# A change to a kernel

A Trainium2 kernel in raw Bass. Each change is traced through the code before it is run; then its result is given, and at the end why.

## The inputs

From the reference program:

~~~python
kernel_name = 'mk_flamingo_gated_d4_seqx_r8_5a9088'
~~~

The reference program's inputs, by name, type and shape:

~~~text
x: float32 [4, 512, 128]
ctx_1024: float32 [4, 77, 128]
mask_Bx1x1xS2_bk0: bool [4, 1, 1, 77]
mask_BxSxS2_bf0: bool [4, 512, 77]
g_xattn: float32 [4]
g_ffn: float32 [4]
L0_xattn_Wq: float32 [128, 128]
L0_xattn_bq: float32 [128]
L0_xattn_Wk: float32 [128, 128]
L0_xattn_bk: float32 [128]
L0_xattn_Wv: float32 [128, 128]
L0_xattn_bv: float32 [128]
L0_xattn_Wo: float32 [128, 128]
L0_xattn_bo: float32 [128]
L0_ffn_w1s: float32 [128, 512]
L0_ffn_w2s: float32 [128, 512]
L0_ffn_w3s: float32 [512, 128]
L0_ffn_W1: float32 [8, 128, 512]
L0_ffn_W2: float32 [8, 128, 512]
L0_ffn_W3: float32 [8, 512, 128]
L0_ffn_Wg: float32 [128, 8]
L1_xattn_Wq: float32 [128, 128]
L1_xattn_Wk: float32 [128, 128]
L1_xattn_Wv: float32 [128, 128]
L1_xattn_Wo: float32 [128, 128]
L1_xattn_rel_bias: float32 [16, 32]
L1_ffn_router_DE: float32 [128, 8]
L1_ffn_w1_eDF: float32 [8, 128, 352]
L1_ffn_w3_eDF: float32 [8, 128, 352]
L1_ffn_w2_eFD: float32 [8, 352, 128]
L1_ffn_ws1_DF: float32 [128, 352]
L1_ffn_ws3_DF: float32 [128, 352]
L1_ffn_ws2_FD: float32 [352, 128]
L2_xattn_wQ_w: float32 [1024, 128]
L2_xattn_wQ_b: float32 [1024]
L2_xattn_wK_w: float32 [1024, 128]
L2_xattn_wK_b: float32 [1024]
L2_xattn_wV_w: float32 [1024, 128]
L2_xattn_wV_b: float32 [1024]
L2_xattn_wOut_w: float32 [128, 1024]
L2_xattn_wOut_b: float32 [128]
L2_ffn_W_exp: float32 [128, 512]
L2_ffn_b_exp: float32 [512]
L2_ffn_up_weights: float32 [9, 256, 2, 2]
L2_ffn_up_bias: float32 [512]
L2_ffn_down_weights: float32 [9, 256, 2, 2]
L2_ffn_W_con: float32 [512, 128]
L2_ffn_b_con: float32 [128]
L2_ffn_down_bias: float32 [128]
L3_xattn_Wq: float32 [128, 128]
L3_xattn_Wkv: float32 [256, 128]
L3_xattn_Wout: float32 [128, 128]
L3_ffn_router_w: float32 [128, 16]
L3_ffn_gate_w: float32 [16, 128, 128]
L3_ffn_up_w: float32 [16, 128, 128]
L3_ffn_down_w: float32 [16, 128, 128]
~~~

## The kernel

This version passes the check below. Parts that the changes do not touch are left out, as marked.

~~~python
import numpy as np
import concourse.bass as bass
from concourse import mybir
from contextlib import ExitStack
P = 128
B, S, SK, D = 4, 512, 77, 128
TOKENS = B * S
TILES = TOKENS // P
QT = S // P
GROUPS = TILES // 4
BK = B * SK
HG = 8
UW = HG * SK
CHUNKS = tuple(min(c, UW - P) for c in range(0, UW, P))
NC = len(CHUNKS)
# ... lines 16 to 18 left out
BUCKETS = 32
# ... lines 20 to 24 left out
STAGES = 9
HID = 512
BIG_ROW = -(2.0 ** 100)
MASKED_L2 = -1e4
def relative_buckets():
    rp = np.arange(DELTAS) - (S - 1)
    half = BUCKETS // 2
# ... lines 32 to 37 left out
def shape_constants():
    c = {}
    c["ident"] = np.eye(P, dtype=np.float32)
    for name, hd in (("heads8", 8), ("heads16", 16)):
        n = P // hd
        c[name] = (np.arange(P)[:, None] // hd == np.arange(n)[None, :]).astype(np.float32)
# ... lines 44 to 51 stand in the diff
    inv = (np.float32(1.0) / np.power(np.float32(10000.0), j / np.float32(16))).astype(np.float32)
    freq = np.arange(S, dtype=np.float32)[None, :] * inv[:, None]
# ... lines 54 to 68 left out
def flamingo_kernel(nc, d, out):
    f32, bf16, i32, u8 = mybir.dt.float32, mybir.dt.bfloat16, mybir.dt.int32, mybir.dt.uint8
    ALU, ACT, AX = mybir.AluOpType, mybir.ActivationFunctionType, mybir.AxisListType
    ds = bass.ds
    ctx = ExitStack()
    with ctx:
        ctx.enter_context(nc.allow_non_contiguous_dma(reason="small vectors and Toeplitz rows"))
        def sb(name, cols, dt=f32, parts=P):
            return ctx.enter_context(nc.sbuf_tensor(name, [parts, cols], dt))
# ... lines 78 to 81 left out
        region_a = sb("region_a", 9 * 1024 + 9 * 512)
        region_b = sb("region_b", 9 * 704 + 9 * 384)
        region_c = sb("region_c", 4 * 16 * SK)
        keys = sb("keys", B * 16 * SK)
# ... lines 86 to 89 left out
        ones_bf = sb("ones_bf", P, bf16)
        ones_row = sb("ones_row", P, parts=1)
# ... lines 92 to 98 stand in the diff
        wo = sb("wo", D)
        wqs = sb("wqs", D)
# ... lines 101 to 107 stand in the diff
        tile_mv = [sb(f"tile_mv{s}", 2) for s in range(2)]
# ... lines 109 to 115 left out
        xin = [sb(f"xin{s}", D) for s in range(2)]
        xnT = [sb(f"xnT{s}", D) for s in range(2)]
        qT = [sb(f"qT{s}", D) for s in range(2)]
# ... lines 119 to 125 left out
        outT = sb("outT", D)
        bucket_hot = xn_all[0:BUCKETS, 0:DELTAS]
# ... lines 128 to 135 stand in the diff
        masked2 = sb("masked2", 1)
        stepped = sb("stepped", 8)
        router_w = sb("router_w", 16)
        hid = [sb(f"hid{s}", HID) for s in range(2)]
        hidT = [sb(f"hidT{s}", HID) for s in range(2)]
# ... lines 141 to 143 left out
        NR = TILES * 16
        region_r = sb("region_r", 10 * NR)
# ... lines 146 to 154 left out
        digits = sb("digits", ROUTED_TILES[3])
# ... lines 156 to 169 stand in the diff
            "rel_stored", "bias_first", "bias_loaded", "reloaded", "xn_ready", "xnT_psum", "xnT_sbuf", "qT_psum",
            "qT_sbuf", "rope_step", "scores_psum", "scores_prep", "row_max_done", "scores_shifted", "probs_ready",
            "probs_inverted", "probs_scaled", "probsT_psum", "probsT_sbuf", "out_psum", "out_inverted", "out_scaled",
            "outT_psum", "outT_sbuf", "proj_psum", "x_new", "stats_done", "mask2_copied", "dve_chain", "pool_chain",
# ... lines 174 to 181 stand in the diff
        gathered = [sem(f"gathered{g}") for g in range(GROUPS)]
# ... lines 183 to 192 left out
        ENGINES = 5
# ... lines 194 to 197 left out
        FFN = {0: dict(E=8, F=HID, act=ACT.Gelu), 1: dict(E=8, F=352, act=ACT.Silu),
# ... lines 199 to 224 left out
        totals, at = {k: 0 for k in s}, []
        totals |= {"xin_pairs": 0, "y_pairs": 0}
        for kind, l, part in phases:
            at.append(dict(totals))
            if kind == "attention":
# ... lines 230 to 240 left out
                for k in ("scores_psum", "row_max_done", "probs_ready", "probsT_psum", "probsT_sbuf"):
                    totals[k] += units
                if l < 2:
# ... lines 244 to 249 stand in the diff
                    totals["mask2_copied"] += TILES
                if l == 3:
                    totals["rope_step"] += 2 * TILES
            if kind == "router":
                totals["xn_ready"] += TILES
                totals["xnT_psum"] += GROUPS
# ... lines 256 to 261 stand in the diff
                for k in ("up_psum", "hid_ready") + (("act_ready",) if kind != "dense" else ()):
                    totals[k] += jobs
# ... lines 264 to 284 left out
        hidT_all = region_c[:, 0:4096]
# ... lines 286 to 289 left out
        ffn_out = {0: y_out, 1: y_out, 3: wide[4:6]}
# ... lines 291 to 305 stand in the diff
            F, E = FFN[l]["F"], FFN[l]["E"]
# ... lines 307 to 327 left out
        out_loads = [
# ... lines 329 to 331 left out
        x_loads = [(x[:, g * 512:(g + 1) * 512].rearrange("p (t e) -> p t e", e=D),
# ... lines 333 to 343 stand in the diff
        def tables(E):
# ... lines 345 to 352 left out
            3: [(router_w[:, :], d["L3_ffn_router_w"])] + tables(16)}
# ... lines 354 to 359 stand in the diff
            3: []}
        next_experts = {
            0: expert_loads(1, ("L1_ffn_ws1_DF", "L1_ffn_ws3_DF", "L1_ffn_ws2_FD"),
# ... lines 363 to 372 stand in the diff
        def ranks_at(l, c, whole):
# ... lines 374 to 388 left out
        def _(sp):
# ... lines 390 to 399 left out
            for no, (kind, l, sub) in enumerate(phases):
# ... lines 401 to 433 left out
                if kind == "dense":
                    for dst, src in ((rope_cos, d["rope_cos"]), (rope_sin, d["rope_sin"])):
                        sp.dma_start(dst, src).then_inc(s["tables_loaded"], 16)
                    sp.wait_ge(s["tables_loaded"], 32)
                if kind == "keys" and l == 1:
                    sp.wait_ge(s["rel_stored"], 16)
                    for q in range(QT):
                        if q == QT - 1:
                            sp.wait_ge(s["down_moved"], 1)
# ... lines 443 to 470 stand in the diff
                    if l == 0:
# ... lines 472 to 509 left out
        def by_head(ap):
            return ap.rearrange("p (a h k) -> p a h k", a=2, k=SK)
# ... lines 512 to 515 left out
        OUT, MIX = 6, 7
        @block.tensor
        def _(pe):
            mm, tr = nc.tensor.matmul, nc.tensor.transpose
            def keys_phase(l, z):
# ... lines 521 to 527 left out
                if l == 3:
                    mm(bank(1, 0, BK), wks[:, :], ctxT[:, :], start=True, stop=True).then_inc(s["kv_psum"], 1)
                pe.wait_ge(s["repeated"], REPEATED[l] + 1)
                for b in range(B):
                    if b >= 2:
                        pe.wait_ge(s["v_taken"], V_TAKEN[l] + b - 1)
                    for c in range(NC):
                        o = 2 * BANK + (b % 2) * 2 * BANK + c * D
                        last = mm(psum[:, o:o + D], repeated[:, b * UW + CHUNKS[c]:b * UW + CHUNKS[c] + P], wv[:, :], start=True, stop=True)
# ... lines 537 to 544 stand in the diff
                    mm(bank(7, 0, DELTAS - BANK, parts=16), rel_T[:, :], bucket_hot[:, BANK:DELTAS], start=True, stop=True)\
                        .then_inc(s["rel_psum"], 1)
# ... lines 547 to 579 stand in the diff
                def normalised(t, k):
                    pe.wait_ge(s["xn_ready"], z["xn_ready"] + t + 1)
                    tr(bank(MIX, 0, D), xin[k][:, :], ident[:, :]).then_inc(s["xnT_psum"], 1)
# ... lines 583 to 590 left out
                def score(t, h, k, kt, first_two):
# ... lines 592 to 599 left out
                    q = (xnT if l == 2 else qT)[kt]
                    b = t // QT
# ... lines 602 to 613 stand in the diff
                    ready = "probs_scaled" if l == 2 else "probs_ready"
# ... lines 615 to 620 left out
                def attend(t, h, k, first_tile):
# ... lines 622 to 624 left out
                    if h == 0 and not first_tile:
                        if l == 2:
# ... lines 627 to 641 stand in the diff
                                      start=i == 0, stop=i == NC - 1)
                    if h == units - 1:
                        last.then_inc(s["proj_psum" if l == 2 else "out_psum"], 1)
# ... lines 645 to 647 left out
                def project(t):
                    pe.wait_ge(s["outT_sbuf"], z["outT_sbuf"] + t + 1)
# ... lines 650 to 658 stand in the diff
                def queries_read(t):
# ... lines 660 to 760 left out
                    up, down = shared_steps("router", 0, l, z)
# ... lines 762 to 771 left out
            def shared_steps(kind, part, l, z):
                F, E = FFN[l]["F"], FFN[l]["E"]
                cs = chunks(F)
                C = len(cs)
                groups = group_range(kind, part)
                def up(g, c):
                    j = (g - groups[0]) * C + c
                    c0, cn = cs[c]
# ... lines 780 to 789 left out
                def down(g):
                    n = g - groups[0]
                    pe.wait_ge(s["hid_ready"], z["hid_ready"] + (n + 1) * C)
                    if n >= 2:
# ... lines 794 to 806 stand in the diff
                up, down = shared_steps(kind, part, l, z)
                groups = group_range(kind, part)
# ... lines 809 to 814 left out
            def routed_phase(l, z):
                F, U = FFN[l]["F"], UNIT[l]
                n = ROUTED_TILES[l] // U
                C = len(chunks(F))
# ... lines 819 to 880 left out
        def _(act):
            run = nc.scalar.activation
            for dst, src in x_loads:
                act.dma_start(dst, src).then_inc(s["x_loaded"], 16)
            for dst, src in out_loads:
# ... lines 886 to 897 stand in the diff
                run(repeated.rearrange("p (b h k) -> p b h k", b=B, k=SK),
                    ctxT[:, :].rearrange("p (b h k) -> p b h k", b=B, h=1).to_broadcast([P, B, HG, SK]), ACT.Copy).then_inc(s["repeated"], 1)
# ... lines 900 to 908 left out
                for h in range(n):
                    run(keys[:, 0:B * n * SK].rearrange("p (b h k) -> p b h k", b=B, k=SK)[:, B // 2:, h, :],
                        kT[:, B // 2 * SK:].rearrange("p (b k) -> p b k", k=SK), ACT.Copy, scale=sel[:, h:h + 1])
# ... lines 912 to 919 stand in the diff
                units = ATT[l]["units"]
                def normalised(t, k):
                    act.wait_ge(s["xnT_psum"], z["xnT_psum"] + t + 1)
                    run(xnT[k][:, :], bank(MIX, 0, D), ACT.Copy).then_inc(s["xnT_sbuf"], 1)
# ... lines 924 to 931 left out
                def exps(t, h, k):
# ... lines 933 to 939 left out
                    for i in range(HG):
                        sums = {"accum_out": row_sum[k][:, i:i + 1]} if l == 2 else {}
                        last = run(P_SLOTS[l][k][:, i * SK:(i + 1) * SK], bank(2 * (k % 2) + i // 4, (i % 4) * SK, (i % 4 + 1) * SK), ACT.Exp,
                                   bias=row_max[k][:, i:i + 1], **sums)
# ... lines 944 to 1007 left out
            def shared_phase(kind, part, l, z):
# ... lines 1009 to 1011 left out
                for g in groups:
                    for c, (c0, cn) in enumerate(cs):
# ... lines 1014 to 1017 left out
                        bias = {"bias": up_col[:, c:c + 1]} if kind == "dense" else {}
                        run(hidT_all[0:cn, h:h + 512], bank(j % 2, parts=cn), FFN[l]["act"], **bias)\
                            .then_inc(s["hid_ready" if kind == "dense" else "act_ready"], 1)
            def routed_phase(l, z):
                F, U = FFN[l]["F"], UNIT[l]
# ... lines 1023 to 1067 left out
        def _(dve):
            tt, copy = nc.vector.tensor_tensor, nc.vector.tensor_copy
            links = [0]
            def link(instruction):
                links[0] += 1
                instruction.then_inc(s["dve_chain"], 1)
                dve.wait_ge(s["dve_chain"], links[0])
# ... lines 1075 to 1078 left out
            nc.vector.memset(minus_half[:, :], -0.5)
# ... lines 1080 to 1087 stand in the diff
            def tile_stats(t, k, n):
                if not (isinstance(n, int) and n < 2):
                    dve.wait_ge(s["rstd_ready"], n - 1)
                step_over(2 * k)
                nc.vector.bn_stats(tile_bn[k][:, :], x_tile(t)).then_inc(s["stats_done"], 1)
                dve.wait_ge(s["stats_done"], n + 1)
                step_over(2 * k + 1)
                nc.vector.bn_aggr(tile_mv[k][:, :], tile_bn[k][:, :]).then_inc(s["mean_var_done"], 1)
# ... lines 1096 to 1107 left out
            def stats_phase(l, sub):
# ... lines 1109 to 1112 left out
                    last = nc.vector.bn_aggr(mean_var[:, 2 * t:2 * t + 2], stats[:, 6 * t:6 * t + 6])
# ... lines 1114 to 1144 stand in the diff
                    dve.wait_ge(s["values_in"], 16 * len(value_loads))
                    copy(earlier[:, :], earlier_f[:, :])
# ... lines 1147 to 1167 left out
                for b in range(B):
                    if b % 2 == 0:
                        key_blocks(b // 2)
                    dve.wait_ge(s["kv_psum"], z["kv_psum"] + (2 if l == 3 else 1) + b + 1)
                    o = 2 * BANK + (b % 2) * 2 * BANK
                    from_v = psum[:, o:o + NC * D].rearrange("p (c u h w) -> p u c h w", c=NC, u=units, w=hd)
                    for u in range(units):
# ... lines 1175 to 1186 stand in the diff
                    place = P_SLOTS[l][p]
                    dve.wait_ge(s["scores_psum"], z["scores_psum"] + u + 1)
                    src = scores(k)
                    if l == 2:
# ... lines 1191 to 1195 left out
                        nc.vector.copy_predicated(src, m, c).then_inc(s["scores_prep"], 1)
                        dve.wait_ge(s["scores_prep"], z["scores_prep"] + u + 1)
# ... lines 1198 to 1200 left out
                        return
# ... lines 1202 to 1210 stand in the diff
                    nc.vector.reduce_max(row_max[p][:, :].rearrange("p (a h) -> p a h", a=2), src, AX.X).then_inc(s["row_max_done"], 1)
                    dve.wait_ge(s["row_max_done"], z["row_max_done"] + u + 1)
                    tt(by_head(place), src, over_keys(row_max[p][:, :]), ALU.subtract).then_inc(s["scores_shifted"], 1)
# ... lines 1214 to 1224 left out
                def scale_out(t, k):
# ... lines 1226 to 1233 left out
                    tt(out_n[k][:, :].rearrange("p (h w) -> p h w", w=w - 1), o[:, :, 0:w - 1],
                       inv.to_broadcast([P, units * HG, w - 1]), ALU.mult).then_inc(s["out_scaled"], 1)
# ... lines 1236 to 1241 stand in the diff
                    if l == 3:
# ... lines 1243 to 1249 left out
                def body(i):
                    for k in range(2):
                        t = 2 * i + k
                        early = isinstance(t, int)
# ... lines 1254 to 1302 left out
            def router_phase(l, z):
# ... lines 1304 to 1310 left out
                    return ap[:, 0:W].rearrange("p (e t) -> p t e", t=TILES)
# ... lines 1312 to 1318 stand in the diff
                first_best(r["logit"], r["hot1"], E)
                link(copy(r_m["m1"][:, :], r_m["m3"][:, :]))
                copy(r_bf[0][:, 0:W], r["hot1"][:, 0:W]).then_inc(s["hots_ready"], 1)
                if l == 3:
                    tt(te(r["prob"]), te(r["logit"]), r_m["m1"][:, :].rearrange("p (t e) -> p t e", e=1)
                       .to_broadcast([P, TILES, E]), ALU.subtract).then_inc(s["softmax_done"], 1)
# ... lines 1325 to 1374 left out
                if l < 2:
                    C = len(chunks(FFN[l]["F"]))
                    cn = chunks(FFN[l]["F"])[-1][1]
# ... lines 1378 to 1381 left out
                    x_group = x[:, 0:512]
                    nc.vector.scalar_tensor_tensor(x_group, bank(6), tanh_g[:, 4 + l:5 + l], x_group, ALU.mult, ALU.add)\
                        .then_inc(s["x_new"], 1)
            def shared_phase(kind, part, l, z):
                cs = chunks(FFN[l]["F"])
                C = len(cs)
                groups = group_range(kind, part)
                def new_x(g):
# ... lines 1390 to 1395 stand in the diff
                        dve.wait_ge(s["x_new"], z["x_new"] + n + 1)
# ... lines 1397 to 1475 left out
        def _(pool):
# ... lines 1477 to 1479 left out
            def link(instruction):
                links[0] += 1
                instruction.then_inc(s["pool_chain"], 1)
                pool.wait_ge(s["pool_chain"], links[0])
# ... lines 1484 to 1514 left out
            def up_butterfly():
# ... lines 1516 to 1527 left out
                def half_stage(n, a):
# ... lines 1529 to 1538 left out
                    def half(buf, which):
# ... lines 1540 to 1558 left out
                nc.gpsimd.tensor_scalar(tile_var[k][:, :], tile_mv[k][:, 1:2], EPS, None, ALU.add).then_inc(s["var_ready"], 1)
                pool.wait_ge(s["var_ready"], z["rstd_ready"] + t + 1)
                tt(rstd[:, ds(t, 1)], tile_var[k][:, :], minus_half[:, 0:1], ALU.pow).then_inc(s["rstd_ready"], 1)
            for no, (kind, l, sub) in enumerate(phases):
# ... lines 1563 to 1565 left out
                if kind == "stats" or (kind == "keys" and l != 3):
                    pool.wait_ge(s["mean_var_done"], z["mean_var_done"] + 1)
# ... lines 1568 to 1570 left out
                elif kind == "routed" and l == 0:
                    load(region_c[:, 0:HID], d["L2_ffn_W_conT"])
                    result = region_c[:, 4096:4096 + HID]
# ... lines 1574 to 1585 stand in the diff
                        for k in range(2):
# ... lines 1587 to 1592 stand in the diff
                            pool.wait_ge(s["scores_prep"], z["scores_prep"] + 2 * (t - 1))
                        nc.gpsimd.tensor_copy(mask2_tile[k][:, :], mask2[:, ds(t * SK, SK)]).then_inc(s["mask2_copied"], 1)
# ... lines 1595 to 1660 left out
    halves = _np.arange(D).reshape(8, 2, 8)[:, ::-1, :].reshape(D)
# ... lines 1662 to 1678 left out
~~~

## The check

Each version is built for the chip and then run in the instruction-level simulator with its race detector on. The run must end, and the outputs must be finite and agree with the reference within bounds. A version can fail by a data race, a semaphore race, a deadlock, NaN or inf, wrong values, a read of memory that it has not written, or a refusal by the build. The simulator fills memory that was never written with NaN and refuses most reads of bytes that still belong to an earlier tile.

## Change 1, to the kernel above

~~~diff
--- before.py
+++ after.py
@@ -44,8 +44,6 @@
     row = np.arange(P)[:, None] + np.array(CHUNKS)[None, :]
     seen = np.array([0] + [c + P for c in CHUNKS[:-1]])[None, :]
     c["row_head"] = ((row[:, :, None] // SK == np.arange(HG)) & (row >= seen)[:, :, None]).astype(np.float32).reshape(P, NC * HG)
-    half, chunk, h = np.ogrid[0:P, 0:8, 0:16]
-    c["half_head"] = ((h == 2 * chunk + half // 64)).astype(np.float32).reshape(P, 8 * 16)
     c["earlier"] = (np.arange(P)[:, None] < np.arange(P)[None, :]).astype(np.float32)
     c["bucket_hot"] = (np.arange(BUCKETS)[:, None] == relative_buckets()[None, ::-1]).astype(np.float32)
     j = np.arange(0, 16, 2, dtype=np.float32)
@@ -92,7 +90,6 @@
         heads8 = sb("heads8", 16)
         heads16 = sb("heads16", 8)
         row_head = sb("row_head", NC * HG)
-        half_head = sb("half_head", 8 * 16)
         wq = sb("wq", D)
         wk = sb("wk", D)
         wv = sb("wv", D)
@@ -101,7 +98,7 @@
         wks = sb("wks", D)
         cols = sb("cols", 4)
         colk2 = sb("colk2", 24)
-        brow = sb("brow", 5 * D, parts=1)
+        brow = sb("brow", 2 * D, parts=1)
         gates_in = sb("gates_in", 8)
         tanh_g = sb("tanh_g", 8)
         tile_bn = [sb(f"tile_bn{s}", 6) for s in range(2)]
@@ -128,8 +125,8 @@
         rel_by_delta = xn_all[0:16, DELTAS:2 * DELTAS]
         rope_cos, rope_sin = xn_all[:, 0:S], xn_all[:, S:2 * S]
         rel_T = sb("rel_T", 16, parts=BUCKETS)
-        mask1_raw = sb("mask1_raw", BK, u8, parts=1)
-        mask1_row = sb("mask1_row", BK, bf16, parts=1)
+        mask1_raw = sb("mask1_raw", BK, u8)
+        bias_x = sb("bias_x", D)
         mask2 = sb("mask2", TILES * SK, u8)
         mask2_tile = [sb(f"mask2_tile{s}", SK, u8) for s in range(2)]
         up_col = sb("up_col", 4)
@@ -156,14 +153,12 @@
         up_fold = sb("up_fold", 2 * HID)
         down_fold = region_a[:, 9 * 1536 - HID:]
         zeros = y_out[0]
-        q_bias = region_r[0:3, 0:B * 16 * SK // 2].bitcast(bf16)
         psum = ctx.enter_context(nc.psum_tensor("psum", [P, 8 * BANK], f32))
         def bank(n, a=0, b=BANK, parts=P):
             return psum[0:parts, n * BANK + a:n * BANK + b]
         sorted_in = [nc.dram_tensor(f"sorted_in{c}", (CHOICE_TILES[3] * P, D), f32).ap() for c in range(2)]
         sorted_out = {l: [nc.dram_tensor(f"sorted_out{l}_{c}", (n * P, D), f32).ap() for c in range(CHOICES[l])]
                       for l, n in CHOICE_TILES.items()}
-        vw_dram = nc.dram_tensor("vw_dram", (B, 2, UW, D), f32).ap()
         rel_dram = nc.dram_tensor("rel_dram", (16, DELTAS), f32)
         s = {n: sem(n) for n in (
             "phase_done", "keys_in", "values_in", "queries_in", "outs_in", "buckets_in", "loaded_rest", "zeros_set", "slots_zeroed", "kv_psum", "kT_ready",
@@ -174,8 +169,8 @@
             "logits_psum", "rank_psum", "hots_ready", "pos_ready", "weights_ready", "scattered", "scattered_second", "up_psum",
             "act_ready", "hid_ready", "y_psum", "y_taken", "bfly_loaded", "stored",
             "v_taken", "down_moved", "repeated", "tables_loaded", "x_loaded", "experts_loaded", "rel_psum",
-            "rel_evac", "kv_evac_v", "kv_evac_a", "vw_zeroed", "rstd_ready", "var_ready", "mean_var_done",
-            "fold_psum", "q_bias_parts", "q_bias_loaded", "vw_stored", "vw_loaded", "gate_ready", "softmax_done",
+            "rel_evac", "v2_taken", "k2_taken", "wq_ones", "vw_taken_v", "vw_taken_a", "keys_taken_v", "keys_taken_a",  "rstd_ready", "var_ready", "mean_var_done",
+            "fold_psum", "bias_masked", "bv_ready", "tanh_ready", "x_biased", "vw_first", "vw_rest", "gate_ready", "softmax_done",
             "combined")}
         xin_loaded = [sem(f"xin_loaded{k}") for k in range(2)]
         bfly_weights = [sem(f"bfly_weights{k}") for k in range(2)]
@@ -244,6 +239,10 @@
                     totals["scores_shifted"] += units
                 if l in (1, 2):
                     totals["scores_prep"] += units
+                if l == 1:
+                    totals["bias_masked"] += TILES
+                if l == 0:
+                    totals["x_biased"] += TILES
                 if l == 2:
                     for k in ("probs_inverted", "probs_scaled"):
                         totals[k] += units
@@ -256,6 +255,8 @@
                 totals["xnT_sbuf"] += GROUPS
                 if l != 2:
                     totals["logits_psum"] += TILES
+                else:
+                    totals["x_biased"] += GROUPS
             if kind in ("shared", "dense") or (kind == "router" and l < 2):
                 groups = len(group_range(kind, part))
                 jobs = groups * len(chunks(FFN[l]["F"]))
@@ -291,15 +292,20 @@
         extra = {0: region_c[:, 0:2 * UW], 1: region_a[:, 6656:6656 + 2 * UW], 2: region_c[:, 0:2 * UW]}
         P_SLOTS = {l: [probs[0][:, :], probs[1][:, :], e[:, 0:UW], e[:, UW:2 * UW]] for l, e in extra.items()}
         P_SLOTS[3] = P_SLOTS[0][0:2]
-        r_bf_parts = hidT[0][:, 0:3 * BK // 2].bitcast(bf16)
         values = {0: region_b, 1: region_a[:, 8192:12288], 3: region_a}
         vw_keys = region_a[0:SK, 0:B * 16 * D]
         vw = region_b[:, 0:B * 2 * NC * D]
+        def vw_group(j):
+            b, g = j // 4, j % 4
+            return vw_keys.rearrange("p (b f i h e) -> p b f i h e", b=B, f=2, h=2, e=D)[:, b, g // 2, :, g % 2, :]
         repeated = region_r[:, 0:B * UW]
         wkT2, wvT2 = region_a[:, 8192:9216], region_a[:, 9216:10240]
         wq2, woT2 = region_a[:, 10240:11264], region_a[:, 11264:12288]
         kT2, vT2 = region_c[:, 0:8 * BK], region_c[:, 8 * BK:16 * BK]
         bias1 = region_c
+        bias1_masked = [region_a[:, 512 + k * 2 * UW:512 + (k + 1) * 2 * UW] for k in range(2)]
+        mask1_add = region_a[:, 512 + 4 * UW:512 + 4 * UW + BK]
+        dense_bias = [region_a[:, 12288 + k * D:12288 + (k + 1) * D] for k in range(2)]
         def rows(name):
             return d[name].rearrange("(a n) -> a n", a=1)
         def expert_loads(l, shared_names, names):
@@ -333,11 +339,9 @@
                     d["x"][g * 512:(g + 1) * 512, :].rearrange("(t p) e -> p t e", p=P)) for g in range(GROUPS)]
         rest_loads = expert_loads(0, ("L0_ffn_w1s", "L0_ffn_w2s", "L0_ffn_w3s"), ("L0_ffn_W1", "L0_ffn_W2", "L0_ffn_W3"))
         rest_loads += [
-            (half_head[:, :], d["half_head"]),
-            (mask1_raw[:, :], d["mask1"]),
+            (mask1_raw[:, :], d["mask1"].to_broadcast([P, BK])),
             (mask2[:, :].rearrange("p (t k) -> p t k", k=SK), d["mask2"].rearrange("(t p) k -> p t k", p=P)),
-            (brow[0:1, 2 * D:3 * D], rows("L2_xattn_wOut_b")), (brow[0:1, 3 * D:4 * D], rows("L2_ffn_b_con")),
-            (brow[0:1, 4 * D:5 * D], rows("L2_ffn_down_bias")),
+            (brow[0:1, D:2 * D], rows("L2_xattn_wOut_b")),
             (colk2[:, 0:8], d["L2_xattn_wQ_b"].rearrange("(c p) -> p c", p=P)),
             (colk2[:, 8:16], d["L2_xattn_wK_b"].rearrange("(c p) -> p c", p=P)),
             (colk2[:, 16:24], d["L2_xattn_wV_b"].rearrange("(c p) -> p c", p=P))]
@@ -354,6 +358,7 @@
         late_loads = {
             0: [(wq[:, :], d["L1_xattn_WqT"]), (wo[:, :], d["L1_xattn_WoT"])],
             1: [(wkT2, d["L2_xattn_WkT"]), (wvT2, d["L2_xattn_WvT"]),
+                (dense_bias[0], rows("L2_ffn_b_con").to_broadcast([P, D])), (dense_bias[1], rows("L2_ffn_down_bias").to_broadcast([P, D])),
                 (wq2.rearrange("p (c e) -> p c e", e=D), d["L2_xattn_wQ_w"].rearrange("(c p) e -> p c e", p=P)),
                 (woT2.rearrange("p (c e) -> p c e", e=D), d["L2_xattn_WoT"].rearrange("(c p) e -> p c e", p=P))],
             2: [(wq[:, :], d["L3_xattn_WqT"]), (wo[:, :], d["L3_xattn_WoT"]), (wqs[:, :], d["L3_xattn_WqT_swapped"])],
@@ -363,10 +368,7 @@
                             ("L1_ffn_w1_eDF", "L1_ffn_w3_eDF", "L1_ffn_w2_eFD")),
             1: [], 2: expert_loads(3, None, ("L3_ffn_gate_w", "L3_ffn_up_w", "L3_ffn_down_w")), 3: []}
         VJ = B
-        KV = {0: dict(kv_psum=0, kv_evac_v=0)}
-        KV[1] = dict(kv_psum=1 + VJ, kv_evac_v=0)
-        KV[2] = dict(kv_psum=2 * (1 + VJ), kv_evac_v=0)
-        KV[3] = dict(kv_psum=2 * (1 + VJ) + 16 + 1 + 16 + B * 4, kv_evac_v=16 + 1 + B * 4)
+        KV = {0: dict(kv_psum=0), 1: dict(kv_psum=1 + VJ), 2: dict(kv_psum=2 * (1 + VJ)), 3: dict(kv_psum=2 * (1 + VJ) + 48)}
         HOTS = {0: 0, 1: 1, 3: 2}
         def logits_at(l):
             return bank(4 if l < 2 else 0, 0, TILES * FFN[l]["E"])
@@ -443,28 +445,22 @@
                         src = bass.AP(rel_dram, q * P, [[1, P], [DELTAS, 16], [1, SK]])
                         sp.dma_start(bias1[:, q * 16 * SK:(q + 1) * 16 * SK].rearrange("p (h k) -> p h k", k=SK), src)\
                             .then_inc(s["bias_loaded" if q else "bias_first"], 16)
-                    sp.wait_ge(s["bias_first"], 16)
                 if kind == "keys" and l == 2:
-                    sp.wait_ge(s["q_bias_parts"], 1)
-                    for part in range(3):
-                        for b in range(B):
-                            at_b = part * BK + b * SK
-                            sp.dma_start(q_bias[part:part + 1, b * 16 * SK:(b + 1) * 16 * SK].rearrange("p (h k) -> p h k", k=SK),
-                                         r_bf_parts[0:16, at_b:at_b + SK]).then_inc(s["q_bias_loaded"], 16)
-                    for b in range(B):
-                        sp.wait_ge(s["kv_evac_v"], KV[2]["kv_evac_v"] + 17 + 4 * (b + 1))
-                        sp.dma_start(vw_dram[b].rearrange("u (h k) e -> k u h e", k=SK),
-                                     vw_keys.rearrange("p (b u h e) -> p b u h e", b=B, u=2, e=D)[:, b, :, :, :]).then_inc(s["vw_stored"], 16)
-                    sp.wait_ge(s["vw_stored"], 16 * B)
-                    sp.wait_ge(s["vw_zeroed"], 1)
-                    vw5 = vw.rearrange("p (b u c e) -> p b u c e", b=B, u=2, e=D)
-                    for b in range(B):
-                        for u in range(2):
-                            sp.dma_start(vw5[:, b, u, 0:NC - 1, :], vw_dram[b, u, 0:(NC - 1) * P, :].rearrange("(c p) e -> p c e", p=P))\
-                                .then_inc(s["vw_loaded"], 16)
-                        sp.dma_start(vw5[P - (UW - (NC - 1) * P):P, b, :, NC - 1, :], vw_dram[b, :, (NC - 1) * P:UW, :].rearrange("u p e -> p u e"))\
-                            .then_inc(s["vw_loaded"], 16)
-                    sp.wait_ge(s["q_bias_loaded"], 16 * 3 * B)
+                    sp.drain().then_inc(s["phase_done"], 1)
+                    from_keys = vw_keys.rearrange("p (b u h e) -> p b u h e", b=B, u=2, e=D)
+                    to_chunks = vw.rearrange("p (b u c e) -> p b u c e", b=B, u=2, e=D)
+                    for b0, b1 in ((0, 1), (1, B)):
+                        sp.wait_ge(s["vw_taken_v"], 2 * b1)
+                        sp.wait_ge(s["vw_taken_a"], 2 * b1)
+                        for h in range(HG):
+                            for c, r0 in enumerate(CHUNKS):
+                                lo = max(h * SK, c * P)
+                                hi = min((h + 1) * SK, (c + 1) * P)
+                                if lo < hi:
+                                    sp.dma_start(to_chunks[lo - r0:hi - r0, b0:b1, :, c, :], from_keys[lo - h * SK:hi - h * SK, b0:b1, :, h, :])\
+                                        .then_inc(s["vw_rest" if b0 else "vw_first"], 16)
+                    sp.wait_ge(s["phase_done"], ENGINES * (no + 1))
+                    continue
                 if kind == "routed":
                     U = UNIT[l]
                     n = ROUTED_TILES[l] // U
@@ -537,8 +533,9 @@
                     last.then_inc(s["kv_psum"], 1)
                 if l == 0:
                     pe.wait_ge(s["outs_in"], 16 * len(out_loads))
-                    mm(bank(1, 0, D, parts=1), cols[:, 2:3], wo[:, :], start=True, stop=False)
-                    mm(bank(1, 0, D, parts=1), ones_row[0:1, 0:1], brow[0:1, 0:D], start=False, stop=True).then_inc(s["rel_psum"], 1)
+                    pe.wait_ge(s["bv_ready"], 1)
+                    mm(bank(1, 0, D), qT[0][:, :], wo[:, :], start=True, stop=False)
+                    mm(bank(1, 0, D), ones_row[0:1, :], brow[0:1, 0:D], start=False, stop=True).then_inc(s["rel_psum"], 1)
                 if l == 0:
                     pe.wait_ge(s["buckets_in"], 16 * len(bucket_loads))
                     mm(bank(6, 0, BANK, parts=16), rel_T[:, :], bucket_hot[:, 0:BANK], start=True, stop=True).then_inc(s["rel_psum"], 1)
@@ -547,33 +544,33 @@
             def keys_phase2(z):
                 for j in range(16):
                     if j >= 8:
-                        pe.wait_ge(s["kv_evac_v"], z["kv_evac_v"] + j - 8 + 1)
-                    w, c = (wkT2, j) if j < 8 else (wvT2, j - 8)
+                        pe.wait_ge(s["v2_taken"], j - 8 + 1)
+                    w, c = (wvT2, j) if j < 8 else (wkT2, j - 8)
                     mm(bank(j % 8, 0, BK), w[:, c * P:(c + 1) * P], ctxT[:, :], start=True, stop=True).then_inc(s["kv_psum"], 1)
-                pe.wait_ge(s["kv_evac_v"], z["kv_evac_v"] + 17)
-                for c in range(8):
-                    last = mm(bank(0, 0, BK, parts=16), hid[1][:, c * 16:(c + 1) * 16], kT2[:, c * BK:(c + 1) * BK], start=c == 0, stop=c == 7)
-                last.then_inc(s["kv_psum"], 1)
-                pe.wait_ge(s["kv_evac_a"], 1)
                 for j in range(B * 4):
-                    if j >= 8:
-                        pe.wait_ge(s["kv_evac_v"], z["kv_evac_v"] + 17 + j - 8 + 1)
+                    if j < 8:
+                        pe.wait_ge(s["k2_taken"], j + 1)
+                    else:
+                        pe.wait_ge(s["vw_taken_a" if j % 2 else "vw_taken_v"], (j - 8) // 2 + 1)
                     b, g = j // 4, j % 4
                     for i in range(4):
                         h = 8 * (g // 2) + 2 * i + g % 2
                         rows_h = slice(64 * (h % 2), 64 * (h % 2) + 64)
-                        last = mm(bank(j % 8, i * D, (i + 1) * D, parts=SK),
-                                  vT2[rows_h, (h // 2) * BK + b * SK:(h // 2) * BK + (b + 1) * SK],
-                                  woT2[rows_h, (h // 2) * P:(h // 2 + 1) * P], start=True, stop=True)
+                        o = bank(j % 8, i * D, (i + 1) * D, parts=SK)
+                        if h == 0:
+                            mm(o, ones_row[0:1, 0:SK], brow[0:1, D:2 * D], start=True, stop=False)
+                        last = mm(o, vT2[rows_h, (h // 2) * BK + b * SK:(h // 2) * BK + (b + 1) * SK],
+                                  woT2[rows_h, (h // 2) * P:(h // 2 + 1) * P], start=h != 0, stop=True)
                     last.then_inc(s["kv_psum"], 1)
+                pe.wait_ge(s["wq_ones"], 1)
                 for h in range(16):
                     rows_h = slice(64 * (h % 2), 64 * (h % 2) + 64)
                     k_h = kT2[rows_h, (h // 2) * BK:(h // 2 + 1) * BK]
-                    if h >= 6:
-                        pe.wait_ge(s["kv_evac_a"], h - 4)
+                    if h < 8:
+                        pe.wait_ge(s["vw_taken_a" if h % 2 else "vw_taken_v"], (8 + h) // 2 + 1)
                     else:
-                        pe.wait_ge(s["kv_evac_v"], z["kv_evac_v"] + 17 + 10 + h + 1)
-                    mm(bank(2 + h % 6, 0, BK), wq2[rows_h, (h // 2) * P:(h // 2 + 1) * P], k_h, start=True, stop=True)\
+                        pe.wait_ge(s["keys_taken_a" if h % 2 else "keys_taken_v"], (h - 8) // 2 + 1)
+                    mm(bank(h % 8, 0, BK), wq2[rows_h, (h // 2) * P:(h // 2 + 1) * P], k_h, start=True, stop=True)\
                         .then_inc(s["kv_psum"], 1)
             def attention_phase(l, z):
                 units = ATT[l]["units"]
@@ -602,12 +599,7 @@
                     for half in range(2):
                         o = bank(2 * k + half, 0, UW // 2)
                         at_k = b * (units * UW) + h * UW + half * (UW // 2)
-                        last = mm(o, q[:, :], keys[:, ds(at_k, UW // 2)], start=True, stop=l in (0, 3))
-                        if l == 1:
-                            last = mm(o, ones_bf[0:1, :], mask1_row[0:1, ds(b * SK, SK)].rearrange("p (a k) -> p a k", a=1)
-                                      .to_broadcast([1, HG // 2, SK]), start=False, stop=True)
-                        if l == 2:
-                            last = mm(o, ones_bf[0:3, :], q_bias[:, ds(at_k, UW // 2)], start=False, stop=True)
+                        last = mm(o, q[:, :], keys[:, at_k:at_k + UW // 2], start=True, stop=True)
                     last.then_inc(s["scores_psum"], 1)
                 def transpose_probs(t, h, k, very_first):
                     u = t * units + h
@@ -627,15 +619,13 @@
                             pe.wait_ge(s["x_new"], z["x_new"] + t)
                         else:
                             pe.wait_ge(s["out_scaled"], z["out_scaled"] + t)
-                    if l == 2 and h == 0 and first_tile:
-                        pe.wait_ge(s["vw_loaded"], 16 * 3 * B)
-                    if l == 2 and h == 0:
-                        mm(bank(OUT, 0, D), ones_row[0:1, :], brow[0:1, 2 * D:3 * D], start=True, stop=False)
+                    if l == 2 and h == 0 and t in (0, QT):
+                        pe.wait_ge(s["vw_rest" if t else "vw_first"], 16 * 12)
                     for i in range(NC):
                         pT = probsT[k][:, i * P:(i + 1) * P]
                         if l == 2:
                             last = mm(bank(OUT, 0, D), pT, vw[:, ds(b * (2 * NC * D) + (h * NC + i) * D, D)],
-                                      start=False, stop=h == 1 and i == NC - 1)
+                                      start=h == 0 and i == 0, stop=h == 1 and i == NC - 1)
                         else:
                             w = HG * (HD[l] + 1)
                             last = mm(bank(OUT, h * w, (h + 1) * w), pT, values[l][:, ds(b * (units * NC * w) + (h * NC + i) * w, w)],
@@ -650,9 +640,7 @@
                     o = bank(OUT, 256, 256 + D) if l == 3 else bank(MIX, 0, D)
                     if l == 3:
                         pe.wait_ge(s["out_scaled"], z["out_scaled"] + (t + 2 if exists(t + 1, TILES) else t + 1))
-                    if l == 0:
-                        mm(o, ones_row[0:1, :], brow[0:1, D:2 * D], start=True, stop=False)
-                    mm(o, outT[:, :], wo[:, :], start=l != 0, stop=True).then_inc(s["proj_psum"], 1)
+                    mm(o, outT[:, :], wo[:, :], start=True, stop=True).then_inc(s["proj_psum"], 1)
                 def new_x_read(t):
                     if l != 2 and exists(t, TILES):
                         pe.wait_ge(s["x_new"], z["x_new"] + t + 1)
@@ -794,13 +782,11 @@
                         pe.wait_ge(s["x_new"], z["x_new"] + n - 1)
                     for i in range(4):
                         o = bank(6 + n % 2, i * D, (i + 1) * D)
-                        if kind == "dense":
-                            mm(o, ones_row[0:1, :], brow[0:1, 3 * D:4 * D], start=True, stop=False)
                         for c, (c0, cn) in enumerate(cs):
                             w = down_fold[:, c * D:(c + 1) * D] if kind == "dense" else \
                                 down_w[l][0:cn, (E * C + c) * D:(E * C + c + 1) * D]
                             h = ((n % 2) * C + c) * 512 + i * P
-                            last = mm(o, hidT_all[0:cn, h:h + P], w, start=c == 0 and kind != "dense", stop=c == C - 1)
+                            last = mm(o, hidT_all[0:cn, h:h + P], w, start=c == 0, stop=c == C - 1)
                     last.then_inc(s["y_psum"], 1)
                 return up, down
             def shared_phase(kind, part, l, z):
@@ -886,12 +872,16 @@
                 act.dma_start(dst, src).then_inc(s["outs_in"], 16)
             def keys_phase(l, z):
                 if l == 2:
-                    act.wait_ge(s["kv_psum"], z["kv_psum"] + 17)
-                    run(hid[0][0:16, 0:BK], bank(0, 0, BK, parts=16), ACT.Copy, scale=0.125).then_inc(s["kv_evac_a"], 1)
-                    for h in range(16):
-                        act.wait_ge(s["kv_psum"], z["kv_psum"] + 33 + h + 1)
+                    for j in range(8):
+                        act.wait_ge(s["kv_psum"], z["kv_psum"] + 8 + j + 1)
+                        run(kT2[:, j * BK:(j + 1) * BK], bank(j, 0, BK), ACT.Identity, bias=colk2[:, 8 + j:9 + j]).then_inc(s["k2_taken"], 1)
+                    for j in range(1, B * 4, 2):
+                        act.wait_ge(s["kv_psum"], z["kv_psum"] + 16 + j + 1)
+                        run(vw_group(j), bank(j % 8, parts=SK).rearrange("p (i e) -> p i e", e=D), ACT.Copy).then_inc(s["vw_taken_a"], 1)
+                    for h in range(1, 16, 2):
+                        act.wait_ge(s["kv_psum"], z["kv_psum"] + 32 + h + 1)
                         run(keys[:, :].rearrange("p (b h k) -> p b h k", b=B, k=SK)[:, :, h, :],
-                            bank(2 + h % 6, 0, BK).rearrange("p (b k) -> p b k", k=SK), ACT.Copy, scale=0.125).then_inc(s["kv_evac_a"], 1)
+                            bank(h % 8, 0, BK).rearrange("p (b k) -> p b k", k=SK), ACT.Copy, scale=0.125).then_inc(s["keys_taken_a"], 1)
                     return
                 if l == 0:
                     act.wait_ge(s["keys_in"], 16 * len(key_loads))
@@ -912,8 +902,7 @@
                 if l == 0:
                     act.wait_ge(s["rel_psum"], 3)
                     act.wait_ge(s["queries_in"], 16 * len(query_loads))
-                    run(tanh_g[:, :], gates_in[:, :], ACT.Tanh)
-                    run(brow[0:1, D:2 * D], bank(1, 0, D, parts=1), ACT.Copy)
+                    run(tanh_g[:, :], gates_in[:, :], ACT.Tanh).then_inc(s["tanh_ready"], 1)
                     run(rel_by_delta[:, 0:BANK], bank(6, 0, BANK, parts=16), ACT.Copy).then_inc(s["rel_evac"], 1)
                     run(rel_by_delta[:, BANK:DELTAS], bank(7, 0, DELTAS - BANK, parts=16), ACT.Copy).then_inc(s["rel_evac"], 1)
             def attention_phase(l, z):
@@ -1080,8 +1069,8 @@
             nc.vector.memset(masked2[:, :], MASKED_L2).then_inc(s["zeros_set"], 1)
             def x_tile(t):
                 return x[:, ds(t * D, D)]
-            def normalise(t, k, out_tile=None):
-                return nc.vector.tensor_scalar(xin[k][:, :] if out_tile is None else out_tile, x_tile(t),
+            def normalise(t, k, out_tile=None, width=D):
+                return nc.vector.tensor_scalar(xin[k][:, 0:width] if out_tile is None else out_tile, x[:, t * D:t * D + width],
                                                mean_var[:, ds(2 * t, 1)], rstd[:, ds(t, 1)], ALU.subtract, ALU.mult)
             def step_over(place):
                 nc.vector.memset(stepped[:, place:place + 1], 0.0)
@@ -1114,31 +1103,31 @@
                 last.then_inc(s["mean_var_done"], 1)
             def keys_phase(l, z):
                 if l == 2:
-                    for j in range(16):
+                    for k in range(2):
+                        nc.vector.memset(xin[k][:, D - 1:D], 1.0)
+                    nc.vector.memset(vw[0:CHUNKS[-2] + P - CHUNKS[-1], :].rearrange("p (b c e) -> p b c e", c=NC, e=D)[:, :, NC - 1, :], 0.0)
+                    for j in range(8):
                         dve.wait_ge(s["kv_psum"], z["kv_psum"] + j + 1)
-                        dst = (kT2 if j < 8 else vT2)[:, (j % 8) * BK:(j % 8 + 1) * BK]
-                        nc.vector.tensor_scalar(dst, bank(j % 8, 0, BK), colk2[:, 8 + j:9 + j], None, ALU.add)\
-                            .then_inc(s["kv_evac_v"], 1)
-                    tt(hid[1][:, 0:128].rearrange("p (c h) -> p c h", h=16), half_head[:, :].rearrange("p (c h) -> p c h", h=16),
-                       colk2[:, 0:8].rearrange("p (c h) -> p c h", h=1).to_broadcast([P, 8, 16]), ALU.mult).then_inc(s["kv_evac_v"], 1)
-                    nc.vector.memset(vw[0:CHUNKS[-2] + P - CHUNKS[-1], :].rearrange("p (b c e) -> p b c e", c=NC, e=D)[:, :, NC - 1, :], 0.0)\
-                        .then_inc(s["vw_zeroed"], 1)
-                    dve.wait_ge(s["kv_evac_a"], 1)
-                    rest = hid[0][0:16, 0:BK]
-                    for part in range(3):
-                        to = r_bf_parts[0:16, part * BK:(part + 1) * BK]
-                        link(copy(to, rest))
-                        if part < 2:
-                            link(tt(rest, rest, to, ALU.subtract))
-                    nc.vector.memset(stepped[:, 0:1], 0.0).then_inc(s["q_bias_parts"], 1)
-                    for j in range(B * 4):
-                        dve.wait_ge(s["kv_psum"], z["kv_psum"] + 17 + j + 1)
-                        b, g = j // 4, j % 4
-                        copy(vw_keys.rearrange("p (b f i h e) -> p b f i h e", b=B, f=2, h=2, e=D)[:, b, g // 2, :, g % 2, :],
-                             bank(j % 8, parts=SK).rearrange("p (i e) -> p i e", e=D)).then_inc(s["kv_evac_v"], 1)
+                        nc.vector.tensor_scalar(vT2[:, j * BK:(j + 1) * BK], bank(j, 0, BK), colk2[:, 16 + j:17 + j], None, ALU.add)\
+                            .then_inc(s["v2_taken"], 1)
+                    wq3 = wq2.rearrange("p (c e) -> p c e", e=D)
+                    link(tt(wq3[:, :, 0:D - 1], wq3[:, :, 0:D - 1], wq3[:, :, D - 1:D].to_broadcast([P, 8, D - 1]), ALU.subtract))
+                    copy(wq3[:, :, D - 1:D], colk2[:, 0:8].rearrange("p (c e) -> p c e", e=1)).then_inc(s["wq_ones"], 1)
+                    for j in range(0, B * 4, 2):
+                        dve.wait_ge(s["kv_psum"], z["kv_psum"] + 16 + j + 1)
+                        copy(vw_group(j), bank(j % 8, parts=SK).rearrange("p (i e) -> p i e", e=D)).then_inc(s["vw_taken_v"], 1)
+                    for h in range(0, 16, 2):
+                        dve.wait_ge(s["kv_psum"], z["kv_psum"] + 32 + h + 1)
+                        nc.vector.tensor_scalar(keys[:, :].rearrange("p (b h k) -> p b h k", b=B, k=SK)[:, :, h, :],
+                                                bank(h % 8, 0, BK).rearrange("p (b k) -> p b k", k=SK), 0.125, None, ALU.mult).then_inc(s["keys_taken_v"], 1)
+                    link(tt(bias_x[:, :], dense_bias[0], dense_bias[1], ALU.add))
+                    nc.vector.tensor_scalar(bias_x[:, :], bias_x[:, :], tanh_g[:, 6:7], None, ALU.mult)
                     return
                 if l == 1:
-                    nc.vector.tensor_scalar(mask1_row[0:1, :], mask1_raw[0:1, :], 0.0, BIG_ROW, ALU.is_equal, ALU.mult)
+                    nc.vector.tensor_scalar(mask1_add, mask1_raw[:, :], 0.0, BIG_ROW, ALU.is_equal, ALU.mult)
+                if l == 0:
+                    dve.wait_ge(s["outs_in"], 16 * len(out_loads))
+                    copy(qT[0][:, :], cols[:, 2:3].to_broadcast([P, D])).then_inc(s["bv_ready"], 1)
                 dve.wait_ge(s["kv_psum"], z["kv_psum"] + (2 if l == 3 else 1))
                 if l == 0:
                     dve.wait_ge(s["queries_in"], 16 * len(query_loads))
@@ -1175,12 +1164,16 @@
                         last = tt(v[:, b, u, :, :, 0:hd], from_v[:, u], row_head[:, :].rearrange("p (c h w) -> p c h w", c=NC, w=1)
                                   .to_broadcast([P, NC, HG, hd]), ALU.mult)
                     last.then_inc(s["v_taken"], 1)
+                if l == 0:
+                    dve.wait_ge(s["rel_psum"], 1)
+                    dve.wait_ge(s["tanh_ready"], 1)
+                    nc.vector.tensor_scalar(bias_x[:, :], bank(1, 0, D), tanh_g[:, 0:1], None, ALU.mult)
             def attention_phase(l, z):
                 units = ATT[l]["units"]
                 def normalised(t, k, first_two):
                     if not first_two:
                         dve.wait_ge(s["xnT_psum"], z["xnT_psum"] + t - 1)
-                    normalise(t, k).then_inc(s["xn_ready"], 1)
+                    normalise(t, k, width=D - 1 if l == 2 else D).then_inc(s["xn_ready"], 1)
                 def shift(t, h, p, first_ones):
                     u = t * units + h
                     k = p % 2
@@ -1202,9 +1195,9 @@
                     if not first_ones:
                         dve.wait_ge(s["probsT_psum"], z["probsT_psum"] + u - len(P_SLOTS[l]) + 1)
                     if l == 1:
-                        if isinstance(t, int) and t == 1 and h == 0:
-                            dve.wait_ge(s["bias_loaded"], 16 * (QT - 1))
-                        tt(by_head(place), src, by_head(bias1[:, ds((t % QT) * (2 * UW) + h * UW, UW)]), ALU.add)\
+                        if h == 0:
+                            dve.wait_ge(s["bias_masked"], z["bias_masked"] + t + 1)
+                        tt(by_head(place), src, by_head(bias1_masked[t % 2][:, h * UW:(h + 1) * UW]), ALU.add)\
                             .then_inc(s["scores_prep"], 1)
                         dve.wait_ge(s["scores_prep"], z["scores_prep"] + u + 1)
                         src = by_head(place)
@@ -1236,6 +1229,8 @@
                 def new_x(t, k):
                     dve.wait_ge(s["proj_psum"], z["proj_psum"] + t + 1)
                     y = bank(OUT, 256, 256 + D) if l == 3 else bank(OUT if l == 2 else MIX, 0, D)
+                    if l == 0:
+                        dve.wait_ge(s["x_biased"], z["x_biased"] + t + 1)
                     update_x(t, k, y, l, z)
                 for t in range(2):
                     normalised(t, t, True)
@@ -1312,7 +1307,6 @@
                 for t in range(TILES):
                     normalise(t, 0, xn_all[:, t * D:(t + 1) * D]).then_inc(s["xn_ready"], 1)
                 if l == 2:
-                    tt(brow[0:1, 3 * D:4 * D], brow[0:1, 3 * D:4 * D], brow[0:1, 4 * D:5 * D], ALU.add)
                     return
                 dve.wait_ge(s["logits_psum"], z["logits_psum"] + TILES)
                 link(copy(r["logit"][:, 0:W], logits_at(l)))
@@ -1390,6 +1384,8 @@
                     n = g - groups[0]
                     dve.wait_ge(s["y_psum"], z["y_psum"] + n + 1)
                     x_group = x[:, g * 512:(g + 1) * 512]
+                    if kind == "dense":
+                        dve.wait_ge(s["x_biased"], TILES + g + 1)
                     nc.vector.scalar_tensor_tensor(x_group, bank(6 + n % 2), tanh_g[:, 4 + l:5 + l], x_group, ALU.mult, ALU.add)\
                         .then_inc(s["x_new"], 1)
                     if kind == "dense":
@@ -1574,12 +1570,22 @@
                     butterfly(region_c[:, 0:HID], result, result, [region_c[:, 1024:1280], region_c[:, 1280:1536]],
                               d["L2_ffn_down_weights"], [region_c[:, 1536:2560], region_c[:, 2560:3584]], 1, list(range(STAGES))[::-1], True)
                 elif kind == "attention" and l == 0:
+                    def bias_to_x(t):
+                        pool.wait_ge(s["xn_ready"], z["xn_ready"] + t + 1)
+                        tt(x[:, t * D:(t + 1) * D], x[:, t * D:(t + 1) * D], bias_x[:, :], ALU.add).then_inc(s["x_biased"], 1)
                     fold_half = up_butterfly()
-                    halves = 2 * STAGES
+                    halves, early, spread = 2 * STAGES, 2, 13
+                    for t in range(3):
+                        bias_to_x(t)
+                    for n in range(early):
+                        fold_half(n // 2, n % 2)
                     for t in range(TILES):
                         tile_rstd(t, t % 2, z)
-                        for n in range(halves * t // TILES, halves * (t + 1) // TILES):
-                            fold_half(n // 2, n % 2)
+                        if t + 3 < TILES:
+                            bias_to_x(t + 3)
+                        if t < spread:
+                            for n in range(early + (halves - early) * t // spread, early + (halves - early) * (t + 1) // spread):
+                                fold_half(n // 2, n % 2)
                     link(tt(up_fold[:, HID:], up_fold[:, HID:], up_bias, ALU.add))
                 elif kind == "dense" or (kind == "attention" and l == 3):
                     def body(i):
@@ -1587,6 +1593,23 @@
                             tile_rstd(2 * i + k, k, z)
                     for i in range(TILES // 2):
                         body(i)
+                elif kind == "attention" and l == 1:
+                    for t in range(TILES):
+                        if t < 2:
+                            pool.wait_ge(s["bias_loaded" if t else "bias_first"], 16 * (QT - 1) if t else 16)
+                        else:
+                            pool.wait_ge(s["scores_prep"], z["scores_prep"] + 2 * (t - 1))
+                        b, q = t // QT, t % QT
+                        tt(bias1_masked[t % 2].rearrange("p (h k) -> p h k", k=SK),
+                           bias1[:, q * 2 * UW:(q + 1) * 2 * UW].rearrange("p (h k) -> p h k", k=SK),
+                           mask1_add[:, b * SK:(b + 1) * SK].rearrange("p (h k) -> p h k", h=1).to_broadcast([P, 2 * HG, SK]), ALU.add)\
+                            .then_inc(s["bias_masked"], 1)
+                elif kind == "router" and l == 2:
+                    for g in range(GROUPS):
+                        pool.wait_ge(s["xn_ready"], z["xn_ready"] + 4 * (g + 1))
+                        x_group = x[:, g * 512:(g + 1) * 512].rearrange("p (t e) -> p t e", e=D)
+                        tt(x_group, x_group, bias_x[:, :].rearrange("p (t e) -> p t e", t=1).to_broadcast([P, 4, D]), ALU.add)\
+                            .then_inc(s["x_biased"], 1)
                 elif kind == "attention" and l == 2:
                     def mask_copy(t, k):
                         if not (isinstance(t, int) and t < 2):
~~~

### Trace

1. Hunks in order.
 - `half_head` goes. `brow` shrinks to 2·D. `mask1_raw` spans 128 partitions, and `bias_x` is new.
 - `q_bias` and `vw_dram` go. Semaphore names are swapped, and totals gain `bias_masked` and `x_biased`.
 - New aliases: `vw_group`, `bias1_masked`, `mask1_add`, `dense_bias`. Loads and the `KV` bases change.
 - SP, keys l=2: direct SBUF-to-SBUF copies replace the DRAM trip.
 - PE: layer 0 bias product, `keys_phase2`, `score`, `attend`, `project` and the dense `down` change.
 - ACT and DVE: new evacuations, `wq_ones`, `bv_ready`, `tanh_ready`; layer 2 normalises to width D-1.
 - Pool: `bias_to_x`, masking for attention l=1, bias for router l=2.

2. Space and aliases. Per partition, -512, -1536 and -616 bytes against +512 is a net shrink. UW = 616. `bias1_masked` takes region_a columns 512..2976 and `mask1_add` 2976..3284. `P_SLOTS[1]` starts at 6656 and `values[1]` at 8192. `dense_bias` takes 12288..12544, between `woT2` (ends 12288) and `down_fold` (13312). The printed aliases do not overlap. Some aliases are left out.

3. Layer 0 bias row. DVE waits `outs_in`, copies `cols[:, 2:3]` into `qT[0]` and increments `bv_ready`; PE waits for it. Every output row is then bv·wo plus `brow`, in bank 1. V products use banks 2 to 5, K uses bank 0, and the rel products use 6 and 7. `rel_psum` gets 1 here and 3 in all. Can DVE at `tanh_ready` block ACT? ACT waits `rel_psum` 3, which PE reaches after `bv_ready`, issued at the start of DVE's phase. There is no cycle. Which list loads `cols` is left out.

4. Does `bias_to_x` deadlock? Pool first needs `xn_ready` 1, 2, 3. DVE normalises tiles 0 and 1 up front, and tile 2 afterwards. `new_x(0)` needs `x_biased` 1, which needs only tile 0. In the middle, Pool after `tile_rstd(5)` waits for `xn_ready` 9, tile 8. DVE needs at most `new_x(7)` before it, hence `x_biased` 8 (given after `tile_rstd(4)`) and `rstd_ready` 6 (just given). At the end, t=13..15 add no bias step. No cycle exists.

5. Race on x in that phase: `normalise(t)` reads x tile t and increments `xn_ready` on completion. Pool then writes the tile and increments `x_biased`, and DVE updates after `x_biased` t+1. The tile has one owner at a time. Half folds run 2 + 16·t//13 up to 2 + 16·13//13 = 18 = 2·STAGES, so all are done.

6. Attention l=1. DVE writes `mask1_add` in the keys phase, and the `phase_done` barrier stands before Pool reads it. Pool t=0 waits `bias_first` 16 and t=1 waits `bias_loaded` 48, which covers q=1..3, so SP's dropped wait is replaced. At t=2 Pool waits `scores_prep` z+2: both units of tile 0 have read slot 0. At t=15 it waits z+28, tiles 0 to 13. DVE waits `bias_masked` z+t+1 at h=0. The sum with -2^100 absorbs bias and score as before. Could the new Pool branch shadow a hidden one for l=1? The following branches are left out; nothing printed shows one.

7. `keys_phase2` counts. V products j=0..7 use bank j; K products j=8..15 wait `v2_taken` j-7 and reuse it. At j=15 the wait is 8, so all of `vT2` is written before its first read.
 - vw j<8 waits `k2_taken` j+1, bank j. vw j=9 waits `vw_taken_a` 1 (j=1's evacuation) and j=14 waits `vw_taken_v` 4 (j=6's).
 - Key h=0 waits `vw_taken_v` 5 (j=8), h=7 waits `vw_taken_a` 8 (j=15), h=8 waits `keys_taken_v` 1 and h=15 waits `keys_taken_a` 4.
 - `kv_psum` is 16+16+16 = 48, matching `KV[3]`; evacuations use z+8, z+16 and z+32.
Each bank changes hands only after its reader completes, as the bank rule in the Trainium skill's "PSUM — Partial Sum Buffer" demands.

8. Output bias in head 0: `start=True` by the ones row, then `start=False` by the head on the same 77×128 block. Later i start on other columns of the bank. That skill page says a first matmul clears bits, not data, so block 0 stands. Layer 2 probabilities are scaled to sum to 1, so head 0 carries the bias once. `attend` then starts with h=0, i=0 only.

9. Query bias by column 127. DVE sets column 127 of `xin` to 1.0 and normalises 127 columns. A normalised row sums to zero, so w_e - w_127 over e<127 equals the old product. The last column now holds `colk2[:, 0:8]`. The subtraction is linked before the copy overwrites column 127, and PE waits `wq_ones`. K bias is 8+j and V bias 16+j, as before. Rounding in the mean is small.

10. The vw copies. CHUNKS = 0, 128, 256, 384, 488. Heads 1, 3, 4 and 6 cross a boundary, so 8+4 = 12 pieces, matching `16 * 12` for each semaphore. Head 6, chunk 4: lo=512, hi=539, destination partitions 24..51, source partitions 50..77. DVE's memset fills partitions 0..24 of chunk 4, disjoint. Head order b,f,i,h equals u and 2i+h, matching PE. Partition is dim 0 on both sides, as the skill page "DMA: Bandwidth & Descriptors" requires. `vw_taken_v` and `_a` of 2 cover batch 0, and 8 cover all.

11. SP increments `phase_done` before those copies. Does anyone read vw unguarded? PE waits `vw_first` 192 at t=0 and `vw_rest` 192 at t=4, the first tile of batch 1. Both are full counts, so partial DMA completion cannot satisfy them. `P_SLOTS[2]` overwrites kT2's columns only after every engine but SP ends the keys phase. SP cannot enter later loads before issuing them.

12. Layer 2 dense bias. `bias_x` is summed with a link, then scaled by `tanh_g[:, 6:7]`, the gate 4+l. Router Pool waits `xn_ready` 4(g+1) and adds. Dense waits 16+g+1, and `x_biased` stood at 16 after layer 0. The counts agree.

13. Weighing: the riskiest new access is PE's read of `vw` while SP's copies outlive the phase; `pe.wait_ge(s["vw_rest" if t else "vw_first"], 16 * 12)` closes it. What remains open is the left-out load lists and Pool branches, with nothing printed against them. The forecast is that the version runs and agrees with the reference.

Verdict before the run: it passes the check (chance of passing: 82 in 100).

### Result

The version passed the check. It also gave the right result on a Trainium2 chip.

## Why change 1 passed

A near version failed with a semaphore race:

~~~text
SemaphoreRace: PE (I-3199) waits for semaphore $179 vw_loaded >= 192, which can be met by SP (I-306) (incremented it to 16), SP (I-307) (incremented it to 32), SP (I-308) (incremented it to 48), SP (I-309) (incremented it to 64), SP (I-310) (incremented it to 80), SP (I-311) (incremented it to 96), SP (I-312) (incremented it to 112), SP (I-313) (incremented it to 128), SP (I-314) (incremented it to 144), SP (I-315) (incremented it to 160), SP (I-316) (incremented it to 176), SP (I-317) (incremented it to 192) and also by SP (I-320) (incremented it to 208), SP (I-321) (incremented it to 224), SP (I-322) (incremented it to 240), SP (I-323) (incremented it to 256), SP (I-324) (incremented it to [cut]
~~~

From that version to this one:

~~~diff
--- before.py
+++ after.py
@@ -170,6 +170,6 @@
             "act_ready", "hid_ready", "y_psum", "y_taken", "bfly_loaded", "stored",
             "v_taken", "down_moved", "repeated", "tables_loaded", "x_loaded", "experts_loaded", "rel_psum",
-            "rel_evac", "v2_taken", "k2_taken", "wq_ones", "vw_taken_v", "vw_taken_a", "keys_taken_v", "keys_taken_a", "vw_zeroed", "rstd_ready", "var_ready", "mean_var_done",
-            "fold_psum", "bias_masked", "bv_ready", "tanh_ready", "x_biased", "vw_loaded", "gate_ready", "softmax_done",
+            "rel_evac", "v2_taken", "k2_taken", "wq_ones", "vw_taken_v", "vw_taken_a", "keys_taken_v", "keys_taken_a",  "rstd_ready", "var_ready", "mean_var_done",
+            "fold_psum", "bias_masked", "bv_ready", "tanh_ready", "x_biased", "vw_first", "vw_rest", "gate_ready", "softmax_done",
             "combined")}
         xin_loaded = [sem(f"xin_loaded{k}") for k in range(2)]
@@ -459,5 +459,5 @@
                                 if lo < hi:
                                     sp.dma_start(to_chunks[lo - r0:hi - r0, b0:b1, :, c, :], from_keys[lo - h * SK:hi - h * SK, b0:b1, :, h, :])\
-                                        .then_inc(s["vw_loaded"], 16)
+                                        .then_inc(s["vw_rest" if b0 else "vw_first"], 16)
                     sp.wait_ge(s["phase_done"], ENGINES * (no + 1))
                     continue
@@ -621,5 +621,5 @@
                             pe.wait_ge(s["out_scaled"], z["out_scaled"] + t)
                     if l == 2 and h == 0 and t in (0, QT):
-                        pe.wait_ge(s["vw_loaded"], 16 * 12 * (1 if t == 0 else 2))
+                        pe.wait_ge(s["vw_rest" if t else "vw_first"], 16 * 12)
                     for i in range(NC):
                         pT = probsT[k][:, i * P:(i + 1) * P]
~~~

The place that could most easily have broken is layer 2's `vw` hand-over. SP increments `phase_done` and only then issues its copies, so the phase barrier does not cover them. PE reads batch 0 at t=0 and the other batches from t=4, after `pe.wait_ge(s["vw_rest" if t else "vw_first"], 16 * 12)`. Each pass over `(0, 1), (1, B)` issues 12 copies of 16, and each semaphore receives only its own pass, so 192 is the full count of exactly the copies that are needed.

The near version put all 24 copies on `vw_loaded` and waited for 192, then 384. Its message says that `vw_loaded >= 192` can be met by I-306 to I-317 and also by I-320 and later ones. Those later increments come from the second pass, which SP can issue before the first has landed, so the count does not show that batch 0 arrived.

The rule comes from the message. The Trainium skill's "DMA: Bandwidth & Descriptors" agrees: with two DMAs in flight on one semaphore, a later one's early engine completions can fill the count. The three hunks give each pass its own name, increment and wait.

The trace in hindsight. The forecast was right. Step 11 decided it, with step 10's count: 8 heads and 4 boundary crossings make 12 copies, 192 per semaphore. It says "Both are full counts", and the split between two semaphores is what makes that true, though it does not name the shared-semaphore danger. One sentence of step 2 is false as written: "The printed aliases do not overlap". `vw_keys` takes region_a columns 0 to 8192 on 77 partitions, which include the columns of `bias1_masked` and `mask1_add`, and `values[1]` shares columns 8192 to 12288 with `wkT2`, `wvT2`, `wq2` and `woT2`. These pairs serve different layers, so what keeps them apart is the order of the phases and loads, not their addresses. Recounted and in agreement: partitions 24 to 51 and 50 to 77 in step 10; 18 half folds; `v2_taken` 8 at j=15; `vw_taken_v` 5 at h=0; 48 for `KV[3]`; `scores_prep` z+28 at t=15. Steps 2, 3 and 6 left doubts on hidden aliases, the load list of `cols` and hidden Pool branches. The pass settles them for the check, and the separate chip run gave the right result.

To carry over. When DMA copies are moved past a phase barrier and consumed in two batches, check that each batch has its own semaphore and that each wait equals that batch's full increment count. A shared semaphore lets the second batch's increments satisfy the first wait, unless they are ordered after that wait or after the first batch's increments.
